# A change to a kernel

A Trainium2 kernel in raw Bass. Each change is traced through the code before it is run; then its result is given, and at the end why.

## The inputs

The reference program's inputs, by name, type and shape:

~~~text
L0_attn_X: float32 [4, 1024, 256]
L0_attn_Wq: float32 [256, 256]
L0_attn_Wk: float32 [256, 256]
L0_attn_Wv: float32 [256, 256]
L0_attn_Wo: float32 [256, 256]
L0_ffn_SU_ug: float32 [256]
L0_ffn_SU_dp: float32 [1024]
L0_ffn_Wscale_ug: float32 [2048]
L0_ffn_Wscale_dp: float32 [256]
L0_ffn_W_up: float32 [1024, 256]
L0_ffn_W_gate: float32 [1024, 256]
L0_ffn_W_down: float32 [256, 1024]
~~~

## The kernel

This version passes the check below. Parts that the changes do not touch are left out, as marked.

~~~python
import concourse.bass as bass
from concourse import mybir
from contextlib import ExitStack
F32 = mybir.dt.float32
F32R = mybir.dt.float32r
BF16 = mybir.dt.bfloat16
ALU = mybir.AluOpType
ACT = mybir.ActivationFunctionType
AX = mybir.AxisListType
P = 128
B, T, D, H, DH = 4, 1024, 256, 16, 16
INTER = 1024
SCALE = DH ** -0.5
EPS = 1e-5
CH = 512
NTOK = B * T
NCHUNK = NTOK // CH
TPC = CH // P
DC = D // P
IB = INTER // P
TB = T // P
HG = 4
NG = H // HG
NU = B * NG
NPAIR = HG // 2
SLOT = 64
NEG = -1.0e30
class Sem:
    def __init__(self, handle, ahead=0):
        self.handle, self.ahead = handle, ahead
    def wait(self, eng, count):
        eng.wait_ge(self.handle, count + self.ahead)
    def wait_apart(self, eng, count, passed):
        self.wait(eng, count)
        eng.sem_inc(passed.handle, 1)
    def by(self, ins, n=1):
        ins.then_inc(self.handle, n)
        return ins
    def give(self, eng):
        if self.ahead:
            eng.sem_inc(self.handle, self.ahead)
class Chain:
    def __init__(self, eng, handle):
        self.eng, self.handle, self.base, self.per, self.k, self.it = eng, handle, 0, 0, 0, 0
    def link(self, ins):
        ins.then_inc(self.handle, 1)
        self.k += 1
        self.eng.wait_ge(self.handle, self.it * self.per + (self.base + self.k))
    def link_apart(self, ins, passed):
        self.link(ins)
        self.eng.sem_inc(passed.handle, 1)
    def enter(self, it, per):
        self.it, self.per = it, per
        self.base += self.k
        self.k = 0
    def leave(self, iterations):
        assert self.k == self.per, (self.k, self.per)
        self.base += self.per * iterations
        self.it, self.per, self.k = 0, 0, 0
def ffn_block(nc, ps, io, scr):
    x_d = io["x"].rearrange("(c t p) d -> c p t d", t=TPC, p=P)
    ctx = ExitStack()
    with ctx:
        sb = lambda name, shape, dt=F32: ctx.enter_context(nc.sbuf_tensor(name, shape, dt))
        sem = lambda name, ahead=0: Sem(ctx.enter_context(nc.semaphore(name)), ahead)
# ... lines 66 to 89 left out
        NHB = 4
# ... lines 91 to 93 left out
        rsb = lambda name, shape, dt=F32: raw.enter_context(nc.sbuf_tensor(name, shape, dt))
        with raw:
            prep_weights(nc, ps, io, rsb, ident, had, cos, sin, su_ug, su_dp, ws_ug, ws_dp,
                         wqkv_hi, wqkv_lo, wug_hi, wug_lo, wd_hi, wd_lo, minus_half)
# ... lines 98 to 123 left out
        dve_chain = ctx.enter_context(nc.semaphore("dve_chain"))
        block = ctx.enter_context(nc.Block())
        def load_x(eng, c, par):
            eng.dma_start(x_sb[:, par], x_d[c]).then_inc(x_in[par].handle, 16)
        @block.sync
        def _(eng):
            for s in (*qkv_out, *y_out):
                s.give(eng)
            load_x(eng, 0, 0)
            load_x(eng, 1, 1)
            with eng.Fori(0, NCHUNK // 2) as it:
                for par in range(2):
                    c = it * 2 + par
                    xn_ok.wait_apart(eng, c + 1, passed)
                    load_x(eng, (c + 2) % NCHUNK, par)
                    rot_ok.wait_apart(eng, TPC * (c + 1), passed)
                    v_ok.wait_apart(eng, TPC * (c + 1), passed)
                    eng.dma_start(scr["qkv"][it, :, :, TPC * par:TPC * (par + 1), :].rearrange("g p t n -> p g t n"),
                                  qkv[par][:, :, :, :]).then_inc(qkv_out[par].handle, 16)
                    y_ok.wait_apart(eng, c + 1, passed)
                    eng.dma_start(scr["gate"][c].rearrange("o p n -> p o n"), y_sb[:, par]).then_inc(y_out[par].handle, 16)
            for par in range(2):
                qkv_out[par].wait(eng, 16 * NCHUNK // 2)
                y_out[par].wait(eng, 16 * NCHUNK // 2)
                x_in[par].wait(eng, 16 * (NCHUNK // 2 + 1))
        @block.gpsimd
        def _(eng):
            def rsqrt(n):
                var_ok.wait(eng, n)
                rstd_ok.by(eng.tensor_tensor(rstd[:, :], var_eps[:, :], minus_half[:, :], op=ALU.pow))
            rsqrt(1)
            with eng.Fori(0, NCHUNK) as c:
                rsqrt(c + 2)
        @block.tensor
        def _(pe):
            def transposes(n, par):
                xn_ok.wait(pe, n + 1)
                for d in range(DC):
                    for t in range(TPC):
                        last = pe.transpose(ps[:, 6 + d, t * P:(t + 1) * P], xn[:, t, d * P:(d + 1) * P], ident[:, :])
                xt_ok.by(last)
            def split_product(out, terms):
                for n, (lhs, rhs) in enumerate(terms):
                    last = pe.matmul(out, lhs, rhs, start=(n == 0), stop=(n == len(terms) - 1))
                return last
            def project(c, par, t):
                n = TPC * c + t
                rot_read.wait(pe, n)
                v_ok.wait(pe, n)
                tok = slice(t * P, (t + 1) * P)
                for bank, cols in ((6, slice(0, 2 * D)), (7, slice(2 * D, 3 * D))):
                    last = split_product(ps[:, bank, 0:cols.stop - cols.start],
                                         [(a[:, d, tok], w[:, d, cols]) for d in range(DC)
                                          for a, w in ((xh[par], wqkv_hi), (xh[par], wqkv_lo), (xl[par], wqkv_hi))])
                qkv_ok.by(last)
            def up_gate(c, par, ib):
                n = IB * c + ib
                hid_ok.wait(pe, n - 1)
                for k in range(2):
                    cols = slice(k * INTER + ib * P, k * INTER + (ib + 1) * P)
                    last = split_product(ps[:, 2 * (ib % 2) + k, :],
                                         [(w[:, d, cols], a[:, d, :]) for d in range(DC)
                                          for w, a in ((wug_hi, xh[par]), (wug_hi, xl[par]), (wug_lo, xh[par]))])
                gu_ok.by(last)
# ... lines 188 to 200 left out
            transposes(0, 0)
            with pe.Fori(0, NCHUNK // 2) as it:
                for par in range(2):
                    c = it * 2 + par
# ... lines 205 to 225 left out
        def _(act):
            v_ok.give(act)
            y_ok.give(act)
            def take_xh(n, par):
                xt_ok.wait(act, n + 1)
                xh_ok.by(act.copy(xh[par][:, :, :], ps[:, 6:8, :]))
            def take_v(c, par, t):
                qkv_ok.wait(act, TPC * c + t + 1)
                if t == 0:
                    qkv_out[par].wait(act, 8 * (c - par))
                v_ok.by(act.copy(qkv[par][:, :, t, 2 * HG * DH:],
                                 ps[:, 7, 0:D].rearrange("p (g n) -> p g n", g=NG)))
            take_xh(0, 0)
            with act.Fori(0, NCHUNK // 2) as it:
                for par in range(2):
                    c = it * 2 + par
                    for ib in range(IB):
                        n = IB * c + ib
                        gu_ok.wait(act, n + 1)
                        silu_ok.by(act.activation(silu[:, ib % 2, :], ps[:, 2 * (ib % 2) + 1, :], ACT.Silu,
                                                  scale=ws_ug[:, IB + ib:IB + ib + 1]))
                        hid_ok.wait(act, n + 1)
                        down_ok.wait(act, n - NHB + 1)
                        hh_ok.by(act.copy(hid_hi[:, ib % NHB, :], hid[:, ib % 2, :]))
                        if ib == 1:
                            take_v(c, par, 0)
                        if ib == 3:
                            take_v(c, par, 1)
                        if ib == 5:
                            take_xh(c + 1, 1 - par)
                    take_v(c, par, 2)
                    take_v(c, par, 3)
                    down_ok.wait(act, IB * (c + 1))
                    y_out[par].wait(act, 8 * (c - par))
                    for o in range(DC):
                        last = act.activation(y_sb[:, par, o, :], ps[:, 4 + o, :], ACT.Silu, scale=ws_dp[:, o:o + 1])
                    y_ok.by(last)
        @block.vector
        def _(dve):
# ... lines 265 to 283 left out
            def take_xl(n, par):
                xt_ok.wait(dve, n + 1)
                xh_ok.wait(dve, n + 1)
                xl_ok.by(dve.tensor_tensor(xl[par][:, :, :], ps[:, 6:8, :], xh[par][:, :, :].bitcast(F32), op=ALU.subtract))
# ... lines 288 to 311 left out
            take_xl(0, 0)
            with dve.Fori(0, NCHUNK // 2) as it:
                ch.enter(it, 4)
                for par in range(2):
# ... lines 316 to 335 left out
                    rotate(c, par, 3)
            ch.leave(NCHUNK // 2)
def prep_weights(nc, ps, io, sb, ident, had, cos, sin, su_ug, su_dp, ws_ug, ws_dp,
                 wqkv_hi, wqkv_lo, wug_hi, wug_lo, wd_hi, wd_lo, minus_half):
    ctx = ExitStack()
    with ctx:
        sem = lambda name: Sem(ctx.enter_context(nc.semaphore(name)))
# ... lines 343 to 355 left out
        NUG = DC * 2 * INTER // CH
        ND = IB * D // CH
        LOADS = 8
        block = ctx.enter_context(nc.Block())
        @block.sync
        def _(eng):
            eng.dma_start(wug[:, :, :], io["wug"].rearrange("(c p) n -> p c n", p=P)).then_inc(ug_in.handle, 16)
            eng.dma_start(wd[:, 0], io["wd"].rearrange("(c p) n -> p c n", p=P)).then_inc(d_in.handle, 16)
        @block.scalar
        def _(act):
            act.dma_start(wqkv[:, :, :], io["wqkv"].rearrange("(c p) n -> p c n", p=P)).then_inc(qkv_in.handle, 16)
            for dst, src in ((had, "had"), (cos, "cos"), (sin, "sin"), (su_ug, "su_ug"), (su_dp, "su_dp"),
                             (ws_ug, "ws_ug"), (ws_dp, "ws_dp")):
                full = tuple(slice(None) for _ in dst.shape)
                act.dma_start(dst[full], io[src]).then_inc(small_in.handle, 16)
            qkv_in.wait(act, 16)
            wq_hi.by(act.copy(wqkv_hi[:, :, :], wqkv[:, :, :]))
            scale_ok.wait(act, 2)
            for n in range(NUG + ND):
                prod.wait(act, n + 1)
                bank = ps[:, n % 8, :]
                if n < NUG:
                    o, cols = n // (NUG // DC), slice(n % (NUG // DC) * CH, (n % (NUG // DC) + 1) * CH)
                    last = act.mul(wug_hi[:, o, cols], bank, su_ug_s[:, o:o + 1])
                else:
                    for k in range(CH // D):
                        ib = (n - NUG) * (CH // D) + k
                        last = act.mul(wd_hi[:, ib, :], bank[:, k * D:(k + 1) * D], su_dp_s[:, ib:ib + 1])
                hi_ok.by(last)
        @block.gpsimd
        def _(eng):
            ones_ok.by(eng.memset(ident[:, :], 0.0))
            eng.memset(minus_half[:, :], -0.5)
            ones_ok.wait(eng, 1)
            ident_ok.by(eng.affine_select(out=ident[:, :], in_=ident[:, :], compare_op=ALU.not_equal, fill=1.0, base=0,
                                          pattern=[[-1, P]], channel_multiplier=1))
        @block.tensor
        def _(pe):
            small_in.wait(pe, 16 * 7)
            for n in range(NUG + ND):
                if n >= 8:
                    lo_ok.wait(pe, n - 7)
                if n < NUG:
                    o, k = n // (NUG // DC), n % (NUG // DC)
                    ug_fold.wait(pe, o + 1)
                    rhs = wug_f[:, o, k * CH:(k + 1) * CH]
                else:
                    d_fold.wait(pe, 3)
                    k = (n - NUG) * (CH // D)
                    rhs = wd[:, 1, k:k + CH // D, :]
                prod.by(pe.matmul(ps[:, n % 8, :], had[:, :], rhs, start=True, stop=True))
        @block.vector
        def _(dve):
            small_in.wait(dve, 16 * 7)
            scale_ok.by(dve.tensor_scalar_mul(su_ug_s[:, :], su_ug[:, :], float(D) ** -0.5))
            scale_ok.by(dve.tensor_scalar_mul(su_dp_s[:, :], su_dp[:, :], float(INTER) ** -0.5))
            ug_in.wait(dve, 16)
            for o, op in ((0, ALU.add), (1, ALU.subtract)):
                ug_fold.by(dve.tensor_tensor(wug_f[:, o, :], wug[:, 0, :], wug[:, 1, :], op=op))
            d_in.wait(dve, 16)
            for stage in range(3):
                step = 1 << stage
                if stage:
                    d_fold.wait(dve, stage)
                src, dst = (wd[:, i].rearrange("p (a two b) n -> p a two b n", two=2, b=step)
                            for i in (stage % 2, 1 - stage % 2))
                for o, op in ((0, ALU.add), (1, ALU.subtract)):
                    last = dve.tensor_tensor(dst[:, :, o], src[:, :, 0], src[:, :, 1], op=op)
                d_fold.by(last)
            wq_hi.wait(dve, 1)
            dve.tensor_tensor(wqkv_lo[:, :, :], wqkv[:, :, :], wqkv_hi[:, :, :].bitcast(F32), op=ALU.subtract)
            for n in range(NUG + ND):
                hi_ok.wait(dve, n + 1)
                bank = ps[:, n % 8, :]
                if n < NUG:
                    o, cols = n // (NUG // DC), slice(n % (NUG // DC) * CH, (n % (NUG // DC) + 1) * CH)
                    last = dve.scalar_tensor_tensor(wug_lo[:, o, cols], bank, su_ug_s[:, o:o + 1],
                                                    wug_hi[:, o, cols].bitcast(F32), ALU.mult, ALU.subtract)
                else:
                    for k in range(CH // D):
                        ib = (n - NUG) * (CH // D) + k
                        last = dve.scalar_tensor_tensor(wd_lo[:, ib, :], bank[:, k * D:(k + 1) * D],
                                                        su_dp_s[:, ib:ib + 1], wd_hi[:, ib, :].bitcast(F32),
                                                        ALU.mult, ALU.subtract)
                lo_ok.by(last)
class OutputOperands:
    RING = 4
    def __init__(self, nc, ctx, io, scr):
        sb = lambda name, shape, dt=F32: ctx.enter_context(nc.sbuf_tensor(name, shape, dt))
        sem = lambda name: Sem(ctx.enter_context(nc.semaphore(name)))
        self.heads = sb("heads_in", [P, self.RING, TPC, D])
        self.gate = sb("gate_in", [P, self.RING, DC, CH])
        self.xt = sb("xt_in", [P, self.RING, DC, CH])
        self.wo = sb("wo_raw", [P, DC, D])
        self.wo_hi = sb("wo_hi", [P, DC, D], F32R)
        self.wo_lo = sb("wo_lo", [P, DC, D], F32R)
        self.wo_in, self.wo_ok = sem("wo_in"), sem("wo_ok")
        self.heads_in = [sem(f"heads_in{r}") for r in range(self.RING)]
        self.more_in = [sem(f"more_in{r}") for r in range(self.RING)]
        self.heads_d, self.gate_d, self.wo_d = scr["heads"], scr["gate"], io["wo"].rearrange("(c p) n -> p c n", p=P)
        self.xt_d = io["xt"].rearrange("(o p) (c n) -> c p o n", p=P, n=CH)
    def load_heads(self, eng, c, r):
        self.heads_in[r].by(eng.dma_start(self.heads[:, r], self.heads_d[c].rearrange("p t g n -> p t (g n)")), 16)
    def load_more(self, eng, c, r):
        self.more_in[r].by(eng.dma_start(self.gate[:, r], self.gate_d[c].rearrange("o p n -> p o n")), 16)
        self.more_in[r].by(eng.dma_start(self.xt[:, r], self.xt_d[c]), 16)
def attention_block(nc, ps, scr, shared):
    QC = T // CH
    STEPS = [(c, j) for c in range(QC) for j in range(TPC * (c + 1))]
    NS = len(STEPS)
    LAG = 2
    RING = 3
    first = lambda c, j: max(0, P * j - CH * c)
    diagonal = lambda c, j: P * j >= CH * c
    TILES = []
    for i in range(TB):
# ... lines 472 to 475 left out
    NT = len(TILES)
    A_TILES = sum(i < TPC for i, _, _, _ in TILES)
    assert NT % 2 == 0
    PER_STEP = [0, 3, 4, 4, 4, 4, 4, 4, 4, 3, 3, 1]
    FILLS = TB // 2
    assert sum(PER_STEP) == NT
    PIECE = [sum(PER_STEP[:s]) for s in range(NS + 1)]
    HEAD = LAG
    ctx = ExitStack()
    with ctx:
        sb = lambda name, shape, dt=F32: ctx.enter_context(nc.sbuf_tensor(name, shape, dt))
        sem = lambda name, ahead=0: Sem(ctx.enter_context(nc.semaphore(name)), ahead)
# ... lines 488 to 495 left out
        v_ones = [sb(f"v_ones{i}", [P, TB, HG, 2 * DH]) for i in range(2)]
        probs = sb("probs", [P, RING, NPAIR, 2, CH])
        maxes = sb("maxes", [P, QC, TB, HG])
        maxes_b = sb("maxes_b", [P, TPC, HG])
# ... lines 500 to 516 left out
        sel_ok = sem("sel_ok")
        pv_ok = sem("pv_ok", RING)
        o_read = sem("o_read", 1)
        ot_ok, o_ok = sem("ot_ok"), sem("o_ok", 1)
        inv_ok = sem("inv_ok")
        o_out = [sem(f"o_out{c}", 16) for c in range(QC)]
        S_BANK, PV_BANK = 0, 4
        WORK = (5, 6, 7)
# ... lines 525 to 531 left out
        NDIAG = sum(diagonal(*s) for s in STEPS)
        block = ctx.enter_context(nc.Block())
        def units(eng, step, window=lambda u, par, it, nxt: None, end=lambda: None):
            for s in range(HEAD):
                step(0, 0, s, True, True, False)
            def steps(u, par, it, left):
                window(u, par, it, left > 0)
                for s in range(HEAD, NS):
                    step(u, par, s, left > 0, left > 1, True)
                if left > 0:
                    for s in range(HEAD):
                        step(u + 1, 1 - par, s, left > 1, left > 2, True)
            with eng.Fori(0, NU // 2 - 1) as it:
                for par in range(2):
                    steps(it * 2 + par, par, it, 3)
# ... lines 547 to 550 left out
        def _(eng):
            for s in (*row_in, *o_out):
                s.give(eng)
            def load(v, b, g):
                if not isinstance(v, int) or v > 0:
                    hi_ok.wait(eng, v)
                    lo_ok.wait(eng, v)
                    v_ok.wait_apart(eng, v, passed)
                loaded_ok.by(eng.dma_start(loaded[:, :, :], scr["qkv"][b, g]), 16)
            def rows(v, par, c):
                mt_read.wait(eng, QC * v + c + 1)
                for h in range(HG):
                    row = SLOT * (h % 2) + 2 * DH
                    row_in[c].by(eng.dma_start(q_t[par][row:row + 1, h % 2, h // 2, c * CH:(c + 1) * CH].bitcast(F32),
                                               shift[c][h:h + HG * (TPC - 1) + 1:HG, :].bitcast(F32)), 16)
            def store(u, c, b, g):
                o_ok.wait_apart(eng, QC * u + c + 1, passed)
                dst = scr["heads"][b * QC + c, :, :, g, :]
                o_out[c].by(eng.dma_start(dst, o_nat[c][:, :, :]), 16)
            load(0, 0, 0)
            load(1, 0, 1)
            shared.wo_in.by(eng.dma_start(shared.wo[:, :, :], shared.wo_d), 16)
            for r in range(shared.RING):
                shared.load_more(eng, r, r)
            rows(0, 0, 0)
            rows(0, 0, 1)
            def window(u, par, it, nxt):
                if not isinstance(u, int):
                    load(u + 2, (it + 1) // 2, ((it + 1) % 2) * 2 + par)
                else:
                    for r in range(RING // 2 * par, RING // 2 * (par + 1)):
                        o_out[r % QC].wait(eng, 16 * NG * (r // QC + 1))
                        shared.load_heads(eng, r, r)
                g = (it % 2) * 2 + par
                for c in range(QC):
                    if nxt:
                        rows(u + 1, 1 - par, c)
                    store(u, c, it // 2, g)
            RING = shared.RING
            units(eng, lambda *a: None, window)
            for c in range(QC):
                o_out[c].wait(eng, 16 * NU)
        @block.gpsimd
        def _(eng):
            consts.by(eng.memset(ident[:, :], 0.0))
            consts.by(eng.memset(mask[:, :], 0.0))
            for i in range(2):
                eng.memset(v_ones[i][:, :, :, DH:], 1.0)
            consts.by(eng.memset(slots[:, :, :, 2 * DH:3 * DH].bitcast(F32), 0.0))
            consts.wait(eng, 3)
            consts.by(eng.affine_select(out=ident[:, :], in_=ident[:, :], compare_op=ALU.not_equal, fill=1.0, base=0,
                                        pattern=[[-1, P]], channel_multiplier=1))
            consts.by(eng.affine_select(out=mask[:, :], in_=mask[:, :], compare_op=ALU.is_ge, fill=NEG, base=0,
                                        pattern=[[-1, P]], channel_multiplier=1))
            consts.by(eng.memset(slots[:, :, HG:, 2 * DH:2 * DH + 1].bitcast(F32), 1.0))
            consts.wait(eng, 6)
            eng.tensor_copy(ident_r[:, :], ident[:, :])
            consts.by(eng.tensor_copy(ident_b[:, :], ident[:, :]))
            def make_hi(v):
                loaded_ok.wait(eng, 16 * (v + 1))
                if not isinstance(v, int) or v > 0:
                    t_ok.wait_apart(eng, 2 * FILLS * v, passed)
                qk = loaded[:, :, 0:2 * HG * DH].rearrange("p t (h d) -> p t h d", d=DH)
                eng.tensor_copy(slots[:, :, :, 0:DH], qk)
                eng.tensor_copy(slots[:, :, 0:HG, DH:2 * DH], qk[:, :, 0:HG, :])
                hi_ok.by(eng.tensor_copy(slots[:, :, HG:, 3 * DH:], qk[:, :, HG:, :]))
            def take_v(v, par):
                src = loaded[:, :, 2 * HG * DH:].rearrange("p t (h d) -> p t h d", d=DH)
                v_ok.by(eng.tensor_copy(v_ones[par][:, :, :, 0:DH], src))
            make_hi(0)
            take_v(0, 0)
            make_hi(1)
            def step(u, par, s, nxt, nxt2, prev):
                if diagonal(*STEPS[s]):
                    for p in range(NPAIR):
                        exp_ok.wait_apart(eng, NPAIR * (NS * u + s) + p + 1, passed)
                        v = probs[:, (NS * par + s) % RING, p, :, 0:P]
                        sel_ok.by(eng.affine_select(out=v, in_=v, compare_op=ALU.is_ge, fill=0.0, base=0,
                                                    pattern=[[0, 2], [1, P]], channel_multiplier=-1))
                if s == TPC - 1:
                    if nxt:
                        take_v(u + 1, 1 - par)
                    if nxt2:
                        make_hi(u + 2)
            units(eng, step)
        @block.tensor
        def _(pe):
            free = {bank: [] for bank in WORK}
            def claim(bank, reader, *more):
                waits = {}
                for s, base, n in (*free[bank], *more):
                    if s not in waits or waits[s][1] < n:
                        waits[s] = (base, n)
                for s, (base, n) in waits.items():
                    s.wait(pe, base + n)
                free[bank] = [reader]
            def to_rows(v, n):
                f, of_k = n // 2, n % 2
                bank = turns["t", n]
                more = [(hi_ok, v, 1), (lo_ok, v, 1)] if n == 0 else []
                claim(bank, (t_dve if of_k else t_act, FILLS * v, f + 1), *more)
                for p in range(NPAIR):
                    for t in range(2):
                        pair = slots[:, 2 * f + t, HG * of_k + 2 * p:HG * of_k + 2 * p + 2, :]
                        last = pe.transpose(ps[:, bank, (2 * p + t) * P:(2 * p + t + 1) * P].bitcast(F32R),
                                            pair.rearrange("p a b -> p (a b)"), ident_r[:, :])
                t_ok.by(last)
            def max_tile(v, par, k):
                i, part, w, heads = TILES[k]
                bank = turns["m", k]
                more = []
                if k == 0 or TILES[k - 1][0] < i:
                    more = [(t_act, FILLS * v, i // 2 + 1), (t_dve, FILLS * v, i // 2 + 1)]
                claim(bank, (tile_read, NT * v, k + 1), *more)
                for n, h in enumerate(heads):
                    masked = part == i // TPC
                    last = pe.matmul(ps[:, bank, n * w:(n + 1) * w], q_t[par][:, h % 2, h // 2, i * P:(i + 1) * P],
                                     k_t[par][:, h // 2, part * CH:part * CH + w], start=True, stop=not masked)
                    if masked:
                        last = pe.matmul(ps[:, bank, (n + 1) * w - P:(n + 1) * w], ident_b[:, :], mask[:, :],
                                         start=False, stop=True)
                tile_ok.by(last)
            def max_rows(v, c):
                found = (tile_read, NT * v, A_TILES) if c == 0 else (maxb_ok, v, 1)
                m = maxes[:, 0, 0:TPC, :] if c == 0 else maxes_b[:, :, :]
                bank = turns["r", c]
                claim(bank, (mt_read, QC * v, c + 1), found)
                mt_ok.by(pe.transpose(ps[0:TPC * HG, bank, 0:P], m.rearrange("p a b -> p (a b)"), ident[:, :]))
            def scores(u, par, s, p):
                c, j = STEPS[s]
                exp_ok.wait(pe, NPAIR * (NS * u + s - 1) + p + 1)
                if j == 0 and p == 0:
                    row_in[c].wait(pe, 16 * HG * (u + 1))
                q0 = CH * c + first(c, j)
                for e in range(2):
                    last = pe.matmul(ps[:, S_BANK + 2 * p + e, 0:CH - first(c, j)],
                                     k_t[par][:, p, j * P:(j + 1) * P],
                                     q_t[par][:, e, p, q0:(c + 1) * CH], start=True, stop=True)
                st_ok.by(last)
            def weigh(u, par, s):
# ... lines 691 to 697 left out
                if j == 0:
                    o_read.wait(pe, QC * u + c)
                r = (NS * par + s) % RING
                for h in range(HG):
                    last = pe.matmul(ps[2 * DH * h:2 * DH * (h + 1), PV_BANK, first(c, j):CH], v_ones[par][:, j, h, :],
                                     probs[:, r, h // 2, h % 2, 0:CH - first(c, j)],
                                     start=(j == 0), stop=(j == TPC * (c + 1) - 1))
                pv_ok.by(last)
            def to_tokens(u, c):
                bank = turns["o", c]
                claim(bank, (o_ok, QC * u, c + 1), (o_read, QC * u, c + 1))
                for t in range(TPC):
                    last = pe.transpose(ps[:, bank, t * P:(t + 1) * P], o_raw[c][:, t * P:(t + 1) * P], ident[:, :])
                ot_ok.by(last)
            consts.wait(pe, 7)
            zeros_ok.wait(pe, 1)
            for _, kind, n in order:
                if kind == "t":
                    to_rows(0, n)
                elif kind == "m":
                    max_tile(0, 0, n)
                elif (kind, n) == ("r", 0):
                    max_rows(0, 0)
            def step(u, par, s, nxt, nxt2, prev):
                v, vpar = u + 1, 1 - par
                tiles = list(range(PIECE[s], PIECE[s + 1])) if nxt else []
                if nxt and s < FILLS:
                    to_rows(v, 2 * s)
                    to_rows(v, 2 * s + 1)
                if s == 1 and prev:
                    weigh(u - 1, vpar, NS - 1)
                scores(u, par, s, 0)
                for k in tiles[:1]:
                    max_tile(v, vpar, k)
                scores(u, par, s, 1)
                for k in tiles[1:2]:
                    max_tile(v, vpar, k)
                if s == 1:
                    max_rows(u, 1)
                if s >= LAG:
                    weigh(u, par, s - LAG)
                elif s == 0 and prev:
                    weigh(u - 1, vpar, NS - 2)
                for k in tiles[2:]:
                    max_tile(v, vpar, k)
                if nxt and s == 5:
                    max_rows(v, 0)
                if s == 7:
                    to_tokens(u, 0)
                if s == 1 and prev:
                    to_tokens(u - 1, 1)
                elif s == 1:
                    claim(turns["o", 1], (o_ok, QC * u, 0))
            def window(u, par, it, nxt):
                if not nxt:
                    return
                for s, kind, n in order:
                    if s < HEAD:
                        free[turns[kind, n]] = [{
                            "t": (t_dve if n % 2 else t_act, FILLS * (u + 1), n // 2 + 1),
                            "m": (tile_read, NT * (u + 1), n + 1),
                            "r": (mt_read, QC * u, 2),
                            "o": (o_ok, QC * u, 0)}[kind]]
            def end():
                for s in range(NS - LAG, NS):
                    weigh(NU - 1, 1, s)
                to_tokens(NU - 1, 1)
            units(pe, step, window, end)
        @block.scalar
        def _(act):
            exp_ok.give(act)
            o_read.give(act)
            t_act.give(act)
            def take_q(v, par, f):
                t_ok.wait(act, 2 * FILLS * v + 2 * f + 1)
                for e in range(2):
                    half = slice(SLOT * e, SLOT * (e + 1))
                    last = act.copy(q_t[par][half, e, :, 2 * f * P:2 * (f + 1) * P],
                                    ps[half, turns["t", 2 * f], :].rearrange("p (x n) -> p x n", x=NPAIR))
                t_act.by(last)
            def take_max(v, c):
                mt_ok.wait(act, QC * v + c + 1)
                row_in[c].wait(act, 16 * HG * v)
                mt_read.by(act.mul(shift[c][:, :], ps[0:TPC * HG, turns["r", c], 0:P], -1.0))
            def exponentials(u, par, s, p):
                c, j = STEPS[s]
                w = CH - first(c, j)
                st_ok.wait(act, NPAIR * (NS * u + s) + p + 1)
                pv_ok.wait(act, NS * u + s - RING + 1)
                bank = S_BANK + 2 * p
                exp_ok.by(act.activation(probs[:, (NS * par + s) % RING, p, :, 0:w], ps[:, bank:bank + 2, 0:w],
                                         ACT.Exp, scale=SCALE))
            def take_o(u, c):
                pv_ok.wait(act, NS * u + (TPC if c == 0 else NS))
                o_read.by(act.copy(o_raw[c][:, :], ps[:, PV_BANK, :]))
            for f in range(FILLS):
                take_q(0, 0, f)
            shared.wo_in.wait(act, 16)
            shared.wo_ok.by(act.copy(shared.wo_hi[:, :, :], shared.wo[:, :, :]))
            take_max(0, 0)
            def step(u, par, s, nxt, nxt2, prev):
                v, vpar = u + 1, 1 - par
                if nxt and s < FILLS:
                    take_q(v, vpar, s)
                exponentials(u, par, s, 0)
                if s == 1 and prev:
                    take_o(u - 1, 1)
                exponentials(u, par, s, 1)
                if s == 1:
                    take_max(u, 1)
                if nxt and s == 5:
                    take_max(v, 0)
                if s == 5:
                    take_o(u, 0)
            units(act, step, end=lambda: take_o(NU - 1, 1))
        @block.vector
        def _(dve):
            for s in (tile_read, pv_ok, t_dve, o_ok):
                s.give(dve)
            for i in range(2):
                for e in range(2):
                    last = dve.memset(q_t[i][SLOT * (1 - e):SLOT * (2 - e), e].bitcast(F32), 0.0)
            zeros_ok.by(last)
            def make_lo(v):
                hi_ok.wait(dve, v + 1)
                qk = loaded[:, :, 0:2 * HG * DH].rearrange("p t (h d) -> p t h d", d=DH)
                dve.tensor_tensor(slots[:, :, 0:HG, 3 * DH:], qk[:, :, 0:HG, :], slots[:, :, 0:HG, 0:DH].bitcast(F32),
                                  op=ALU.subtract)
                lo_ok.by(dve.tensor_tensor(slots[:, :, HG:, DH:2 * DH], qk[:, :, HG:, :],
                                           slots[:, :, HG:, 0:DH].bitcast(F32), op=ALU.subtract))
            def take_k(v, par, f):
                t_ok.wait(dve, 2 * FILLS * v + 2 * f + 2)
                t_dve.by(dve.tensor_copy(k_t[par][:, :, 2 * f * P:2 * (f + 1) * P],
                                         ps[:, turns["t", 2 * f + 1], :].rearrange("p (x n) -> p x n", x=NPAIR)))
            def read_tile(v, k):
                i, part, w, heads = TILES[k]
                tile_ok.wait(dve, NT * v + k + 1)
                n = len(heads)
                tile_read.by(dve.tensor_reduce(maxes[:, part, i, heads[0]:heads[-1] + 1],
                                               ps[:, turns["m", k], 0:n * w].rearrange("p (h k) -> p h k", h=n),
                                               axis=AX.X, op=ALU.max))
            def both_parts(v):
                tile_read.wait(dve, NT * (v + 1))
                maxb_ok.by(dve.tensor_tensor(maxes_b[:, :, :], maxes[:, 0, TPC:, :], maxes[:, 1, TPC:, :], op=ALU.max))
            def normalise(u, c):
                ot_ok.wait(dve, QC * u + c + 1)
                rows = ps[:, turns["o", c], :].rearrange("p (t h d) -> p t h d", t=TPC, d=2 * DH)
                inv = o_inv[:, c]
                inv_ok.by(dve.reciprocal(inv, rows[:, :, :, DH]))
                inv_ok.wait(dve, QC * u + c + 1)
                o_out[c].wait(dve, 16 * u)
                o_ok.by(dve.tensor_tensor(o_nat[c][:, :, :].rearrange("p t (h d) -> p t h d", d=DH), rows[:, :, :, 0:DH],
                                          inv.rearrange("p t (h one) -> p t h one", one=1)
                                          .to_broadcast([P, TPC, HG, DH]), op=ALU.mult))
            make_lo(0)
            for _, kind, n in order:
                if kind == "m":
                    read_tile(0, n)
                elif kind == "t" and n % 2:
                    take_k(0, 0, n // 2)
            both_parts(0)
            make_lo(1)
            shared.wo_ok.wait(dve, 1)
            shared.wo_ok.by(dve.tensor_tensor(shared.wo_lo[:, :, :], shared.wo[:, :, :],
                                              shared.wo_hi[:, :, :].bitcast(F32), op=ALU.subtract))
            def step(u, par, s, nxt, nxt2, prev):
                v = u + 1
                if nxt and s < FILLS:
                    take_k(v, 1 - par, s)
                if s == 8:
                    normalise(u, 0)
                if nxt:
                    for k in range(PIECE[s], PIECE[s + 1]):
                        read_tile(v, k)
                    if s == NS - 1:
                        both_parts(v)
                if s == 1 and prev:
                    normalise(u - 1, 1)
                if nxt2 and s == 9:
                    make_lo(v + 1)
            units(dve, step, end=lambda: normalise(NU - 1, 1))
def output_block(nc, ps, io, shared):
    out_d = io["out"].rearrange("(o p) (c n) -> c p o n", p=P, n=CH)
    RING = shared.RING
    ctx = ExitStack()
    with ctx:
        sb = lambda name, shape, dt=F32: ctx.enter_context(nc.sbuf_tensor(name, shape, dt))
        sem = lambda name, ahead=0: Sem(ctx.enter_context(nc.semaphore(name)), ahead)
        ident = sb("o_ident", [P, P])
        o_hi = [sb(f"o_hi{i}", [P, DC, CH], F32R) for i in range(2)]
        o_lo = [sb(f"o_lo{i}", [P, DC, CH], F32R) for i in range(2)]
        prod = [sb(f"prod_sb{i}", [P, DC, CH]) for i in range(2)]
        res = [sb(f"res{i}", [P, DC, CH]) for i in range(2)]
        passed = sem("o_passed")
        consts = sem("o_consts")
        t_ok, hi_ok, lo_ok = sem("o_t_ok"), sem("o_hi_ok", 2), sem("o_lo_ok", 2)
        s_ok = sem("s_ok", 2)
        gated = sem("gated", 2)
        res_ok = sem("res_ok", 2)
        res_out = [sem(f"res_out{i}", 16) for i in range(2)]
        block = ctx.enter_context(nc.Block())
        def chunks(eng, body):
            with eng.Fori(0, NCHUNK // RING) as it:
                for r in range(RING):
                    body(it * RING + r, r % 2, r, it)
        @block.sync
        def _(eng):
            for s in res_out:
                s.give(eng)
            def body(c, par, r, it):
                res_ok.wait_apart(eng, c + 1, passed)
                res_out[par].by(eng.dma_start(out_d[c], res[par][:, :, :]), 16)
                shared.load_heads(eng, (c + RING) % NCHUNK, r)
                shared.load_more(eng, (c + RING) % NCHUNK, r)
            chunks(eng, body)
            for par in range(2):
                res_out[par].wait(eng, 16 * NCHUNK // 2)
            for r in range(RING):
                shared.heads_in[r].wait(eng, 16 * (NCHUNK // RING + 1))
                shared.more_in[r].wait(eng, 32 * (NCHUNK // RING + 1))
        @block.gpsimd
        def _(eng):
            res_ok.give(eng)
            consts.by(eng.memset(ident[:, :], 0.0))
            consts.wait(eng, 1)
            consts.by(eng.affine_select(out=ident[:, :], in_=ident[:, :], compare_op=ALU.not_equal, fill=1.0, base=0,
                                        pattern=[[-1, P]], channel_multiplier=1))
            def body(c, par, r, it):
                gated.wait(eng, c + 1)
                res_out[par].wait(eng, 16 * (it * (RING // 2) + r // 2))
                res_ok.by(eng.tensor_tensor(res[par][:, :, :], prod[par][:, :, :], shared.xt[:, r], op=ALU.add))
            chunks(eng, body)
        @block.tensor
        def _(pe):
            def transposes(c, par, r, it):
                hi_ok.wait(pe, c - 1)
                lo_ok.wait(pe, c - 1)
                shared.heads_in[r].wait(pe, 16 * (it + 1))
                for d in range(DC):
                    for t in range(TPC):
                        last = pe.transpose(ps[:, 2 * par + d, t * P:(t + 1) * P],
                                            shared.heads[:, r, t, d * P:(d + 1) * P], ident[:, :])
                t_ok.by(last)
            def body(c, par, r, it):
                transposes(c + 1, 1 - par, (r + 1) % RING, it + (r + 1) // RING)
                hi_ok.wait(pe, c + 1)
                lo_ok.wait(pe, c + 1)
                gated.wait(pe, c - 1)
                for o in range(DC):
                    cols = slice(o * P, (o + 1) * P)
                    terms = [(w[:, d, cols], a[:, d, :]) for d in range(DC)
                             for w, a in ((shared.wo_hi, o_hi[par]), (shared.wo_lo, o_hi[par]),
                                          (shared.wo_hi, o_lo[par]))]
                    for n, (w, a) in enumerate(terms):
                        last = pe.matmul(ps[:, 4 + 2 * par + o, :], w, a, start=(n == 0), stop=(n == len(terms) - 1))
                s_ok.by(last)
            consts.wait(pe, 2)
            transposes(0, 0, 0, 0)
            chunks(pe, body)
        @block.scalar
        def _(act):
            hi_ok.give(act)
            def high(c, par):
                t_ok.wait(act, c + 1)
                s_ok.wait(act, c - 1)
                hi_ok.by(act.copy(o_hi[par][:, :, :], ps[:, 2 * par:2 * par + 2, :]))
            high(0, 0)
            chunks(act, lambda c, par, r, it: high(c + 1, 1 - par))
        @block.vector
        def _(dve):
            for s in (lo_ok, gated, s_ok):
                s.give(dve)
            def low(c, par):
                hi_ok.wait(dve, c + 1)
                lo_ok.by(dve.tensor_tensor(o_lo[par][:, :, :], ps[:, 2 * par:2 * par + 2, :],
                                           o_hi[par][:, :, :].bitcast(F32), op=ALU.subtract))
            def body(c, par, r, it):
                low(c + 1, 1 - par)
                s_ok.wait(dve, c + 1)
                res_ok.wait(dve, c - 1)
                shared.more_in[r].wait(dve, 32 * (it + 1))
                gated.by(dve.tensor_tensor(prod[par][:, :, :], ps[:, 4 + 2 * par:6 + 2 * par, :], shared.gate[:, r],
                                           op=ALU.mult))
            low(0, 0)
            chunks(dve, body)
def build(nc, io):
    scr = {
        "qkv": nc.dram_tensor("scr_qkv", (B, NG, P, TB, 3 * HG * DH), F32).ap(),
        "gate": nc.dram_tensor("scr_gate", (NCHUNK, DC, P, CH), F32).ap(),
        "heads": nc.dram_tensor("scr_heads", (NCHUNK, P, TPC, NG, HG * DH), F32).ap(),
    }
    with nc.psum_tensor("ps", [P, 8, CH], F32) as ps:
        ffn_block(nc, ps, io, scr)
        with ExitStack() as ctx:
            shared = OutputOperands(nc, ctx, io, scr)
            attention_block(nc, ps, scr, shared)
            output_block(nc, ps, io, shared)
def kernel(L0_attn_X, L0_attn_Wq, L0_attn_Wk, L0_attn_Wv, L0_attn_Wo, L0_ffn_SU_ug, L0_ffn_SU_dp,
           L0_ffn_Wscale_ug, L0_ffn_Wscale_dp, L0_ffn_W_up, L0_ffn_W_gate, L0_ffn_W_down):
    import numpy as np
    import concourse.bacc as bacc
    from concourse.bass_utils import run_bass_kernel_spmd
    lay = lambda a: np.ascontiguousarray(np.asarray(a))
    columns = lambda v: lay(np.asarray(v).reshape(-1, P).T)
    x = lay(L0_attn_X).reshape(NTOK, D)
    had = np.ones((1, 1), np.float32)
    while had.shape[0] < P:
        had = np.block([[had, had], [had, -had]])
    theta = np.float32(10000.0) ** (np.float32(-2.0) * np.arange(DH // 2, dtype=np.float32) / np.float32(DH))
    angles = np.arange(T, dtype=np.float32)[:, None] * theta[None, :].astype(np.float32)
    cos = np.repeat(np.cos(angles), 2, axis=1).astype(np.float32)
    sin = np.stack([-np.sin(angles), np.sin(angles)], axis=-1).reshape(T, DH).astype(np.float32)
    tokens = lambda a: lay(a.reshape(TB, P, DH).transpose(1, 0, 2))
    arrays = {
        "x": x,
        "xt": lay(x.T),
        "wqkv": lay(np.concatenate([np.asarray(w).T for w in (L0_attn_Wq, L0_attn_Wk, L0_attn_Wv)], axis=1)),
        "wo": lay(np.asarray(L0_attn_Wo).T),
        "wug": lay(np.concatenate([np.asarray(w).T for w in (L0_ffn_W_up, L0_ffn_W_gate)], axis=1)),
        "wd": lay(np.asarray(L0_ffn_W_down).T),
        "su_ug": columns(L0_ffn_SU_ug),
        "su_dp": columns(L0_ffn_SU_dp),
        "ws_ug": columns(L0_ffn_Wscale_ug),
        "ws_dp": columns(L0_ffn_Wscale_dp),
        "had": lay(had.astype(np.float32)),
        "cos": tokens(cos),
        "sin": tokens(sin),
    }
    nc = bacc.Bacc("TRN2", target_bir_lowering=False, num_devices=1)
    io = {n: nc.dram_tensor("in_" + n, a.shape, mybir.dt.from_np(a.dtype), kind="ExternalInput").ap()
          for n, a in arrays.items()}
    io["out"] = nc.dram_tensor("out_t", (D, NTOK), F32, kind="ExternalOutput").ap()
    build(nc, io)
    r = run_bass_kernel_spmd(nc, [{"in_" + n: a for n, a in arrays.items()}], core_ids=[0])
    return np.ascontiguousarray(r.results[0]["out_t"].T).reshape(B, T, D)
~~~

## The check

Each version is built for the chip and then run in the instruction-level simulator with its race detector on. The run must end, and the outputs must be finite and agree with the reference within bounds. A version can fail by a data race, a semaphore race, a deadlock, NaN or inf, wrong values, a read of memory that it has not written, or a refusal by the build. The simulator fills memory that was never written with NaN and refuses most reads of bytes that still belong to an earlier tile.

## Change 1, to the kernel above

~~~diff
--- before.py
+++ after.py
@@ -897,24 +897,25 @@
         res_out = [sem(f"res_out{i}", 16) for i in range(2)]
         block = ctx.enter_context(nc.Block())
         def chunks(eng, body):
-            with eng.Fori(0, NCHUNK // RING) as it:
+            last = NCHUNK // RING - 1
+            with eng.Fori(0, last) as it:
                 for r in range(RING):
-                    body(it * RING + r, r % 2, r, it)
+                    body(it * RING + r, r % 2, r, it, True, True)
+            for r in range(RING):
+                body(last * RING + r, r % 2, r, last, r < RING - 1, False)
         @block.sync
         def _(eng):
             for s in res_out:
                 s.give(eng)
-            def body(c, par, r, it):
+            def body(c, par, r, it, nxt, more):
                 res_ok.wait_apart(eng, c + 1, passed)
                 res_out[par].by(eng.dma_start(out_d[c], res[par][:, :, :]), 16)
-                shared.load_heads(eng, (c + RING) % NCHUNK, r)
-                shared.load_more(eng, (c + RING) % NCHUNK, r)
+                if more:
+                    shared.load_heads(eng, (it + 1) * RING + r, r)
+                    shared.load_more(eng, (it + 1) * RING + r, r)
             chunks(eng, body)
             for par in range(2):
                 res_out[par].wait(eng, 16 * NCHUNK // 2)
-            for r in range(RING):
-                shared.heads_in[r].wait(eng, 16 * (NCHUNK // RING + 1))
-                shared.more_in[r].wait(eng, 32 * (NCHUNK // RING + 1))
         @block.gpsimd
         def _(eng):
             res_ok.give(eng)
@@ -922,7 +923,7 @@
             consts.wait(eng, 1)
             consts.by(eng.affine_select(out=ident[:, :], in_=ident[:, :], compare_op=ALU.not_equal, fill=1.0, base=0,
                                         pattern=[[-1, P]], channel_multiplier=1))
-            def body(c, par, r, it):
+            def body(c, par, r, it, nxt, more):
                 gated.wait(eng, c + 1)
                 res_out[par].wait(eng, 16 * (it * (RING // 2) + r // 2))
                 res_ok.by(eng.tensor_tensor(res[par][:, :, :], prod[par][:, :, :], shared.xt[:, r], op=ALU.add))
@@ -938,8 +939,9 @@
                         last = pe.transpose(ps[:, 2 * par + d, t * P:(t + 1) * P],
                                             shared.heads[:, r, t, d * P:(d + 1) * P], ident[:, :])
                 t_ok.by(last)
-            def body(c, par, r, it):
-                transposes(c + 1, 1 - par, (r + 1) % RING, it + (r + 1) // RING)
+            def body(c, par, r, it, nxt, more):
+                if nxt:
+                    transposes(c + 1, 1 - par, (r + 1) % RING, it + (r + 1) // RING)
                 hi_ok.wait(pe, c + 1)
                 lo_ok.wait(pe, c + 1)
                 gated.wait(pe, c - 1)
@@ -962,7 +964,7 @@
                 s_ok.wait(act, c - 1)
                 hi_ok.by(act.copy(o_hi[par][:, :, :], ps[:, 2 * par:2 * par + 2, :]))
             high(0, 0)
-            chunks(act, lambda c, par, r, it: high(c + 1, 1 - par))
+            chunks(act, lambda c, par, r, it, nxt, more: high(c + 1, 1 - par) if nxt else None)
         @block.vector
         def _(dve):
             for s in (lo_ok, gated, s_ok):
@@ -971,8 +973,9 @@
                 hi_ok.wait(dve, c + 1)
                 lo_ok.by(dve.tensor_tensor(o_lo[par][:, :, :], ps[:, 2 * par:2 * par + 2, :],
                                            o_hi[par][:, :, :].bitcast(F32), op=ALU.subtract))
-            def body(c, par, r, it):
-                low(c + 1, 1 - par)
+            def body(c, par, r, it, nxt, more):
+                if nxt:
+                    low(c + 1, 1 - par)
                 s_ok.wait(dve, c + 1)
                 res_ok.wait(dve, c - 1)
                 shared.more_in[r].wait(dve, 32 * (it + 1))
~~~

### Trace

1. The diff, in order.
 - `chunks`: the loop shrinks to `Fori(0, last)`. The final ring round becomes a Python-unrolled peel, and two flags, `nxt` and `more`, go to each body.
 - sync: the reload of `heads`, `gate` and `xt` slots happens only under `more`. Its index becomes `(it + 1) * RING + r` instead of the modulo. The closing waits on `heads_in` and `more_in` are removed.
 - gpsimd: only the signature changes (`res`, `prod`, `xt`, `gated`, `res_out`, `res_ok`).
 - tensor: `transposes(c + 1, ...)` is conditional on `nxt` (PSUM banks 0-3, `t_ok`).
 - scalar: `high(c + 1, ...)` is conditional (`o_hi`, `hi_ok`).
 - vector: `low(c + 1, ...)` is conditional (`o_lo`, `lo_ok`).

2. Trip arithmetic. `NCHUNK = NTOK // CH = 4096 // 512 = 8`, `RING = 4`, `last = 8 // 4 - 1 = 1`. The loop runs once with `it` = 0 and c = 0..3. The peel runs `it` = 1 with c = 4, 5, 6, 7 and par = 0, 1, 0, 1. All eight chunks occur once. `nxt` is `r < RING - 1`, so it is false only for c = 7. Every engine goes through `chunks`, so each sees the same sequence. The name `last` inside `chunks` is local; the `last` in the PE functions is assigned in their own scopes, so neither disturbs the other.

3. Sync indices. In the loop, `load_heads(eng, (it + 1) * RING + r, r)` gives chunks 4, 5, 6, 7 into slots 0..3, within the eight chunks of `scr["heads"]`. `load_more` uses the same indices for `gate_d` and `xt_d`, also in range. In the peel `more` is False and nothing is loaded. The old modulo gave the same 4..7 in round 0, then 0..3 in round 1; only the second set, which reached no output, is gone. A peeled `out_d[c]` has a plain integer index, the same kind that `load_more(eng, r, r)` applies to the identically rearranged `xt_d`. Shapes stay [P, DC, CH] on both sides.

4. Do the loads still meet every wait? The attention block issues one `heads_in[r]` load per slot (16) and two `more_in[r]` loads (32). For the slots' heads, `window` with integer `u` covers r = 0, 1 at par 0 and r = 2, 3 at par 1. The output loop adds 16 and 32. Totals are 32 and 64.
 PE: `heads_in[r].wait(pe, 16 * (it + 1))`. The first call, `transposes(0, 0, 0, 0)`, asks for 16. At c = 3 the arguments are `(4, 0, 0, 0 + 4 // 4)`, asking for 32 on slot 0. At c = 6 they are `(7, 1, 3, 1)`, asking for 32 on slot 3. The call at c = 7, which would have asked for 48, is skipped. Every demand is met.
 DVE: `more_in[r].wait(dve, 32 * (it + 1))` asks for 32, then 64. Met.

5. Can a reload overwrite a slot still being read? Take slot 0: reload of chunk 4 follows `res_ok.wait_apart(eng, 1, passed)`. That increment comes from the gpsimd add for chunk 0, which has read `xt[:, 0]`. The add waited `gated` 1, from the DVE product that read `gate[:, 0]`. The product waited `s_ok` 1, after the matmuls of chunk 0, which waited `hi_ok` 1, after `t_ok` 1, after PE read `heads[:, 0]`. All three readers are complete. The same chain covers slots 1 to 3.
 Could the second round's increments satisfy the first round's wait? The chain also puts PE's 16-wait and DVE's 32-wait before the reload, so no. The Trainium skill's DMA page warns that two DMAs sharing a semaphore give no intermediate meaning. Here each `more_in` wait asks for the full sum of both loads, so partial counts are never used.

6. The removed closing waits: can a load remain in flight when the sync engine ends? Round-1 `heads` loads are each waited by PE before `transposes(4..7)`. Round-1 `gate` and `xt` loads are each waited by DVE at 64 before its product. The final `res_out` waits on sync depend on those products through `gated` and `res_ok`. No unconsumed load exists, because the wrap loads that needed those waits are removed with them.
 gpsimd reads `xt` with no wait of its own on `more_in`; `gated.wait(eng, c + 1)` follows DVE's wait, so chunk 7's read has landed data.

7. Counts at the end.
 - `t_ok`: one prologue plus c = 0..6, total 8. ACT's `high(7)` waits `t_ok` 8.
 - `hi_ok`: 2 given plus 8. PE at c = 7 waits 8 + 2 = 10. Met.
 - `lo_ok`: 2 given plus `low(0)` and `low(1..7)`, total 10. PE's wait of 10 is met.
 - `s_ok`: 2 + 8; DVE's wait at c = 7 is 10. ACT's `high(7)` asks `s_ok.wait(act, 6)`, that is 8, given by chunks 0..5.
 - `gated`: 2 + 8; gpsimd at c = 7 waits 10; PE waits 6 + 2 = 8 there.
 - `res_ok`: 2 + 8; sync waits 10, DVE waits 8.
 - `res_out[par]`: 16 given plus four stores, 80; the closing wait is 64 + 16 = 80.
 Is there a cycle at c = 7? PE waits for ACT and DVE work on chunk 7 issued during c = 6, which needs only `transposes(7)`, also issued at c = 6 before PE's matmuls. No cycle.

8. `res` reuse across the peel boundary. At c = 4, gpsimd waits `res_out[0]` for 16 * (1 * 2 + 0) + 16 = 48: given, plus stores of c = 0 and 2. At c = 7 it waits 16 * 3 + 16 = 64 on `res_out[1]`: given plus stores 1, 3, 5. Each store is waited before `res[par]` is overwritten, and successive stores on one semaphore are ordered by that wait, so increments of two stores cannot substitute for each other.

9. Neighbours where an instruction vanished. On DVE at c = 7 the product for 6 is directly followed by the product for 7. These write `prod[0]` and `prod[1]` and read banks 4-5 and 6-7, with no shared data. On PE at c = 7, the matmuls of chunk 6 (banks 4, 5) are followed by those of chunk 7 (banks 6, 7) after the `hi_ok`, `lo_ok` and `gated` waits. Does DVE's read of bank 6 collide with PE? `s_ok.wait(dve, 8)` follows the last matmul there. ACT and DVE on banks 2-3 for chunk 7 are ordered by `hi_ok.wait(dve, c + 1)`; no later transposes touch those banks.

10. DRAM sources of round 1: `scr["heads"]` is written by attention stores, and its sync stream ends with `o_out[c].wait(eng, 16 * NU)` before this block. `scr["gate"]` stores are awaited at the end of the FFN. The move loads nothing earlier than before. The left-out `units` detail does not bear on this.

11. One residual: the loop now makes one trip. The expressions `it * RING + r` and `(it + 1) * RING + r` are ordinary affine forms, and the printed attention code already uses `it + 1`. Nothing printed rejects a one-trip loop.

12. Weighing. The riskiest access is the PE read of `heads` for chunks 4 to 7, now across the loop-to-peel boundary. `shared.heads_in[r].wait(pe, 16 * (it + 1))`, with a total of 32 per slot, closes it. The dropped waits go with the dropped loads and every semaphore total balances. The forecast is a pass, with a small remainder for the one-trip loop.

Verdict before the run: it passes the check (chance of passing: 93 in 100).

### Result

The version passed the check.

## Why change 1 passed

A near version deadlocked:

~~~text
DeadlockException: Deadlock detected!
simulate(): machine quiescent with 22 timeline(s) still parked — deadlock:
  The program has branches, so an instruction said to be still to come may never run.
  Core 0: PE is stuck at I-5370 (Matmult, kernel.py:939): heads_in0 (Sem141) is 16 and must be >= 32. Everything found on this core that adds to it has run; SP I-1583 (DMACopy, kernel.py:458) is the last in program order.
  Core 0: DVE is stuck 
~~~

From that version to this one (the hunks that bear on the fault; 4 others are left out):

~~~diff
--- before.py
+++ after.py
@@ -901,15 +901,15 @@
             with eng.Fori(0, last) as it:
                 for r in range(RING):
-                    body(it * RING + r, r % 2, r, it, True)
+                    body(it * RING + r, r % 2, r, it, True, True)
             for r in range(RING):
-                body(last * RING + r, r % 2, r, last, r < RING - 1)
+                body(last * RING + r, r % 2, r, last, r < RING - 1, False)
         @block.sync
         def _(eng):
             for s in res_out:
                 s.give(eng)
-            def body(c, par, r, it, nxt):
+            def body(c, par, r, it, nxt, more):
                 res_ok.wait_apart(eng, c + 1, passed)
                 res_out[par].by(eng.dma_start(out_d[c], res[par][:, :, :]), 16)
-                if not isinstance(it, int):
+                if more:
                     shared.load_heads(eng, (it + 1) * RING + r, r)
                     shared.load_more(eng, (it + 1) * RING + r, r)
~~~

The place most easily broken is the second ring round: chunks 4 to 7 need their slots reloaded exactly once. With `last = NCHUNK // RING - 1` equal to 1, the loop body must still issue those loads. The line that ensures it is `if more:`, with `more` passed as True from the loop and False from the peel.

The near version decided this by `if not isinstance(it, int)`. Its message shows `heads_in0` at 16 with 32 demanded. Everything found that adds to it had run, and the last adder was SP I-1583. PE was stuck at a `Matmult`, consistent with the transpose of chunk 4 behind `shared.heads_in[r].wait(pe, 16 * (it + 1))`. So the in-loop reload was missing from the program. Likely a `Fori` of one trip hands the body a Python int; the message does not say so, and the loop's implementation is not printed.

The rule comes from the code: 16 from attention plus 16 from the in-loop reload must meet the wait of 32. Likewise `more_in[r]` reaches 32 plus 32, meeting 64. Wraparound loads and their closing waits leave together. The pass is a simulator result; a chip was not run.

The trace in hindsight. The forecast was right. Steps 3 and 4 decided it, by counting the reloads against the waits.

Step 7 is false in "which needs only `transposes(7)`": ACT's `high(7)` also has `s_ok.wait(act, c - 1)`, a count of 6, so it needs the matmuls of chunks 0 to 5. These precede it, so no cycle follows.

Step 11's "ordinary affine forms" is likely wrong: the near run points to a plain int for the one-trip loop. The pass settles its doubt about whether such a loop is accepted.

Step 4 rests partly on left-out lines of `units`, for the integer `u` and both values of `par` in the tail.

To carry over. When a peel cuts a loop to one trip, check that work meant for the loop is chosen by an explicit flag rather than by the type of the loop variable, and recount the increments against each wait.
